# Latent-KV rotary attention followed by a top-2 mixture of eight experts

A Trainium2 kernel in raw Bass, and a series of changes to it. Each change is traced through the code, then its result is given.

`attention` runs all engines over batches of 256 tokens in a software pipeline: `run_steps` calls each engine's `step` with batches at offsets from -2 to 4, some steps unrolled and the rest in a `Fori` of `RING` = 3 batches per trip. Buffers have one, two or three slots, and hand-written semaphores order every producer and consumer, with thresholds computed from `b.idx` or `b.turn`. The tensor engine fills PSUM, the scalar engine applies `Exp` and copies results out, the vector engine does maxima, splits, rope products and the layer norm, and GpSimd does masks, rope sums and `pow`. `experts` then scatters token rows into per-expert areas through the two-slot `staged` buffer, runs the expert tiles with a ring of `XRING` = 6, and combines two weighted outputs per token with a final layer norm in groups of `GT` = 4 tiles.

## The inputs

The reference program's inputs, by name, type and shape:

~~~text
L0_attn_x: float32 [32, 256, 128]
L0_attn_W_kv: float32 [128, 32]
L0_attn_g_kv: float32 [32]
L0_attn_W_kdec: float32 [32, 128]
L0_attn_W_vdec: float32 [32, 128]
L0_attn_W_q: float32 [128, 64]
L0_attn_W_qdec: float32 [64, 128]
L0_attn_W_krope: float32 [128, 512]
L0_attn_W_qrope: float32 [64, 512]
L0_attn_W_o: float32 [128, 128]
L0_ffn_gate_w: float32 [8, 128]
L0_ffn_w1: float32 [8, 128, 512]
L0_ffn_b1: float32 [8, 512]
L0_ffn_w2: float32 [8, 512, 128]
L0_ffn_b2: float32 [8, 128]
~~~

## The kernel

This version passes the check below. Parts that the changes do not touch are left out, as marked.

~~~python
import numpy as np
from contextlib import ExitStack
import concourse.bass as bass
from concourse import mybir
ALU = mybir.AluOpType
ACT = mybir.ActivationFunctionType
AX = mybir.AxisListType
F32 = mybir.dt.float32
F16 = mybir.dt.float16
BF16 = mybir.dt.bfloat16
I32 = mybir.dt.int32
P = 128
C = 128
T = 256
RB = T // P
H = 16
DC = 8
DR = 32
QR = 64
KR = 32
NG = 4
SROWS = 3 * (DR + DC)
MROW = SROWS
MSCALE = 32768.0
RING = 3
UNITS = 12
STACK = 8 * 16
NLOADS = 23
NCONSTS = 12
E = 8
HID = 512
HC = HID // P
ROWS = RB * P
ROWLEN = C + 4
GT = 4
XRING = 6
def route_tiles(n):
    return 2 * n // ROWS + E
def room(n):
    return n + ROWS
class Batch:
    def __init__(self, idx, turn, slot, par):
        self.idx, self.turn, self.slot, self.par = idx, turn, slot, par
def wait(eng, sem, value):
    if isinstance(value, int) and value <= 0:
        return
    eng.wait_ge(sem, value)
def counts(eng, *values):
    return [v if isinstance(v, int) else eng.to_reg(v) for v in values]
def run_steps(eng, nb, step, back=-2, ahead=4, ring=RING):
    def fixed(t):
        def at(d):
            b = t + d
            return Batch(b, b // ring, b % ring, b % 2) if 0 <= b < nb else None
        return at
    first = 2
    turns = (nb - ahead - first) // ring
    for t in range(-ahead, first):
        step(fixed(t))
    if turns > 0:
        with eng.Fori(0, turns) as i:
            for q in range(ring):
                def at(d):
                    k = first + q + d
                    return Batch(i * ring + k, i + k // ring, k % ring, k % 2)
                step(at)
    for t in range(first + max(turns, 0) * ring, nb - back):
        step(fixed(t))
def attention(nc, logits, x, W_kv, g_kv, W_kdec, W_vdec, W_q, W_qdec, W_krope, W_qrope, W_o, gate_wT, cos_t, sin_t, x1_dram, scratch):
    NB = x.shape[0]
    SCALE = float(DC + DR) ** -0.5
    with ExitStack() as ctx:
        def sb(name, shape, dt):
            return ctx.enter_context(nc.sbuf_tensor(name, shape, dt))
        def psum(name, shape, dt):
            return ctx.enter_context(nc.psum_tensor(name, shape, dt))
        def sem(name):
            return ctx.enter_context(nc.semaphore(name))
# ... lines 79 to 206 left out
        with nc.Block() as block:
# ... lines 208 to 213 left out
            def _(sp):
# ... lines 215 to 244 left out
                def step(at):
                    if b := at(4):
                        wait(sp, x_lo_made, b.idx - RING + 1)
                        sp.dma_start(x_in[:, b.slot], rows(b)(x)).then_inc(x_loaded[b.slot], 16)
                    if b := at(0):
                        wait(sp, resid_made, b.idx - RING + 1)
                        sp.dma_start(x_res[:, b.slot], rows(b)(x)).then_inc(res_loaded[b.slot], 16)
                    if b := at(0):
                        wait(sp, neg_maxT_copied, b.idx + 1)
                        sp.dma_start(q_stack[MROW:MROW + 1, b.slot], neg_maxT[:, b.slot]).then_inc(max_row_in[b.slot], 16)
                    if b := at(-2):
                        wait(sp, x1_made, 2 * b.idx + 2)
                        sp.dma_start(rows(b)(x1_dram), x1[:, b.slot]).then_inc(x1_stored[b.slot], 16)
                    if b := at(2):
                        wait(sp, exp_in, UNITS * (b.idx - RING + 1))
                        wait(sp, consts_made, NCONSTS)
                        wait(sp, parked[b.slot], 32 * (b.turn + 1))
                        stack(b, 0, k_stack, 0, 0, 2)
                        stack(b, 1, q_stack, 0, 0, 1)
                        stack(b, 1, q_stack, 1, 0, 2)
                        stack(b, 0, k_stack, 2, 0, 1)
                    if b := at(3):
                        wait(sp, stacked[b.slot], STACK * b.turn)
                        wait(sp, r_hi_made, 4 * b.idx + 2)
                        wait(sp, k_lo_made, 2 * b.idx + 2)
                        wait(sp, c_lo_made, b.idx + 1)
                        park(b, 0)
                        wait(sp, r_hi_made, 4 * b.idx + 4)
                        wait(sp, q_lo_made, 2 * b.idx + 2)
                        park(b, 1)
# ... lines 275 to 278 left out
            def _(pool):
                g = nc.gpsimd
                n = [0]
                def made(ins):
                    ins.then_inc(consts_made, 1)
                    n[0] += 1
                made(g.memset(neghalf[:, :], -0.5))
# ... lines 286 to 288 left out
                made(g.memset(v_aug[:, :, :, :, :], 0.0))
                pool.wait_ge(consts_made, n[0])
                made(g.memset(k_stack[96:128, :, :, :], MSCALE))
                pool.wait_ge(consts_made, n[0])
                for m in (ident, ident16, identb):
                    made(g.affine_select(out=m[:, :], in_=m[:, :], compare_op=ALU.not_equal, fill=1.0,
# ... lines 295 to 299 left out
                def rope_sum_of(b, n):
                    s = n % 2
                    wait(pool, sin_done, 4 * b.idx + n + 1)
                    wait(pool, r_hi_made, 4 * b.idx + n - 1)
                    if n < 2:
                        wait(pool, q_lo_made, 2 * b.idx - 1 + n)
                    else:
                        wait(pool, k_lo_made, 2 * b.idx + n - 1)
                    g.tensor_tensor(rope_sum[:, s], rope_cos[:, s], rope_sin[:, s], ALU.add).then_inc(sum_done, 1)
                def k_lo(b, n):
                    wait(pool, r_hi_made, 4 * b.idx + n + 1)
                    if n == 0:
                        wait_parked(pool, b)
                    g.tensor_tensor(parts[:, 0, 1, 2 * n:2 * n + 2, :],
                                    rope_sum[:, n].rearrange("p (g t) -> p g t", g=2),
                                    parts[:, 0, 0, 2 * n:2 * n + 2, :], ALU.subtract).then_inc(k_lo_made, 1)
                def mask(b, a):
                    exps, = counts(pool, UNITS * b.idx + 3 * a + 3)
                    pool.wait_ge(consts_made, NCONSTS)
                    wait(pool, exp_done, exps)
                    for k, tile in enumerate((p0[:, 4 * a:4 * a + 4, 0:P], p1[:, 4 * a:4 * a + 4, :])):
                        ins = g.affine_select(out=tile, in_=tile, compare_op=ALU.is_ge, fill=fill0, base=0,
                                              pattern=[[0, 4], [1, P]], channel_multiplier=-1)
                        ins.then_inc(masked, 1)
                def rstd_kv_of(b):
                    reads, used = counts(pool, 4 * b.idx + 4, b.idx)
                    pool.wait_ge(consts_made, NCONSTS)
                    wait(pool, qkv_read, reads)
                    wait(pool, kvn_made, used)
                    g.tensor_scalar(ms[:, :], ssq[:, b.slot], 1.0 / KR, 1e-6, ALU.mult, ALU.add).then_inc(ms_made, 1)
                    wait(pool, ms_made, b.idx + 1)
                    g.tensor_tensor(rstd_kv[:, :], ms[:, :], neghalf[:, :], ALU.pow).then_inc(rstd_kv_made, 1)
                def x_lo(b):
                    wait(pool, x_hi_made, b.idx + 1)
                    g.tensor_tensor(x_split[:, 1], x_in[:, b.slot].rearrange("p r c -> p (r c)"), x_split[:, 0],
                                    ALU.subtract).then_inc(x_lo_made, 1)
                def rstd1_of(b):
                    variances, used = counts(pool, 2 * b.idx + 2, 2 * b.idx)
                    pool.wait_ge(consts_made, NCONSTS)
                    wait(pool, var_made, variances)
                    wait(pool, x1_made, used)
                    g.tensor_scalar(var_eps[:, :], mean_var[:, :, 1], 1e-5, None, ALU.add).then_inc(eps_added, 1)
                    wait(pool, eps_added, b.idx + 1)
                    g.tensor_tensor(rstd1[:, :], var_eps[:, :], neghalf[:, :], ALU.pow).then_inc(rstd1_made, 1)
                fill0 = g.to_reg(0.0)
                def step(at):
                    if b := at(3):
                        rstd_kv_of(b)
                    if b := at(-1):
                        mask(b, 2)
                    if b := at(3):
                        rope_sum_of(b, 0)
                        k_lo(b, 0)
                    if b := at(-1):
                        mask(b, 3)
                    if b := at(3):
                        rope_sum_of(b, 1)
                        k_lo(b, 1)
                    if b := at(4):
                        x_lo(b)
                    if b := at(0):
                        mask(b, 0)
                    if b := at(3):
                        rope_sum_of(b, 2)
                    if b := at(0):
                        mask(b, 1)
                    if b := at(3):
                        rope_sum_of(b, 3)
                    if b := at(-1):
                        rstd1_of(b)
                run_steps(pool, NB, step)
            @block.scalar
            def _(act):
# ... lines 373 to 382 left out
                def qkv_copy(b):
# ... lines 384 to 386 left out
                    for r in range(RB):
                        a.activation(sq_junk[:, r], pq[:, r, QR:QR + KR], ACT.Square,
                                     accum_out=ssq[:, b.slot, r:r + 1]).then_inc(qkv_read, 1)
                    copy(qkv[:, :, :], pq).then_inc(qkv_read, 1)
                    wait(act, splitT_ready, b.idx)
                    copy(qkv_split[:, :, 0, :], pq[:, :, 0:QR]).then_inc(qkv_read, 1)
                def splitT_copy(b):
                    act.wait_ge(splitT_ready, b.idx + 1)
                    copy(qkvT[:, b.slot].rearrange("p s t -> p (s t)"), f16_proj[:, 0:512]).then_inc(splitT_copied, 1)
                def c_hi_of(b):
                    act.wait_ge(content_ready, b.idx + 1)
                    wait_parked(act, b)
                    copy(parts[:, :, 0, NG], ps_proj[:, :].rearrange("p (s t) -> p s t", s=2)).then_inc(c_hi_made, 1)
                def v_copy(b):
                    act.wait_ge(v_ready, b.idx + 1)
                    copy(v_aug[:, b.slot, :, :, 0:DC].rearrange("p r h d -> p (r h) d"),
                         ps_proj[:, 0:RB * P].rearrange("p (n d) -> p n d", d=DC)).then_inc(v_copied, 1)
                def r_hi_of(b, n):
                    act.wait_ge(sum_done, b.idx * 4 + n + 1)
                    if n == 0:
                        wait_parked(act, b)
                    g = 2 * (n % 2)
                    copy(parts[:, n // 2, 0, g:g + 2, :].rearrange("p g t -> p (g t)"),
                         rope_sum[:, n % 2]).then_inc(r_hi_made, 1)
# ... lines 411 to 413 left out
                def exp(b, u):
                    act.wait_ge(exp_in, b.idx * UNITS + u + 1)
                    grp, r = u // 3, u % 3
                    if r == 0:
# ... lines 418 to 420 left out
                    else:
                        dst = p1[:, 4 * grp:4 * grp + 4, :].rearrange("p h t -> p (h t)")
                    a.activation(dst, ps_exp[:, u % 2], ACT.Exp, scale=SCALE).then_inc(exp_done, 1)
                def oT_copy(b, half):
                    act.wait_ge(pv_done, b.idx * 2 + half + 1)
                    if half == 0:
                        wait(act, o_ready, 2 * b.idx)
                    copy(oT[:, 2 * half:2 * half + 2, :].rearrange("p g t -> p (g t)"), ps_out[:, :]).then_inc(oT_copied, 1)
                def onT_copy(b):
                    act.wait_ge(onT_ready, b.idx + 1)
                    copy(onT[:, :], ps_out[:, 0:T]).then_inc(onT_copied, 1)
                def x1T_copy(b):
                    act.wait_ge(x1T_ready, b.idx + 1)
                    copy(x1T[:, :], ps_out[:, 0:T]).then_inc(x1T_copied, 1)
                def logits_copy(b):
                    act.wait_ge(logits_ready, b.idx + 1)
                    src = ps_out[:, 0:RB * 8].rearrange("p (r e) -> p r e", r=RB)
                    copy(logits[:, bass.ds(b.idx * RB, RB), :], src).then_inc(logits_copied, 1)
                def step(at):
                    for s in range(UNITS):
                        if b := at(-1 if s < 4 else 0):
                            exp(b, (s - 4) % UNITS)
                        if s == 1 and (b := at(0)):
                            neg_maxT_copy(b)
                        if s == 1 and (b := at(-2)):
                            x1T_copy(b)
                        if s == 2 and (b := at(3)):
                            splitT_copy(b)
                            r_hi_of(b, 0)
                        if s == 2 and (b := at(-2)):
                            logits_copy(b)
                        if s == 4 and (b := at(3)):
                            c_hi_of(b)
                        if s == 5 and (b := at(3)):
                            r_hi_of(b, 1)
                        if s == 5 and (b := at(-1)):
                            oT_copy(b, 1)
                        if s == 5 and (b := at(4)):
                            x_hi(b)
                        if s == 7 and (b := at(2)):
                            v_copy(b)
                        if s == 8 and (b := at(-1)):
                            onT_copy(b)
                        if s == 8 and (b := at(3)):
                            r_hi_of(b, 2)
                        if s == 9 and (b := at(4)):
                            xT_copy(b)
                        if s == 10 and (b := at(3)):
                            r_hi_of(b, 3)
                        if s == 11 and (b := at(0)):
                            oT_copy(b, 0)
                        if s == 11 and (b := at(4)):
                            qkv_copy(b)
                act.wait_ge(consts_made, NCONSTS)
                run_steps(act, NB, step)
            @block.vector
            def _(dve):
# ... lines 478 to 483 left out
                def by_dim(a):
                    return a.rearrange("p (h d) -> p d h", h=H)
                dve.wait_ge(const_in, 16 * NLOADS)
                v.tensor_copy(w_qkv[:, 0], raws[:, 0, 0:QR + KR]).then_inc(dve_step, 1)
                n[0] += 1
# ... lines 489 to 500 left out
                for k in range(2):
                    v.tensor_scalar(raws[:, 2 + k], raws[:, 2 + k], gk[:, 0:1], None, ALU.mult).then_inc(dve_step, 1)
                    n[0] += 1
                dve.wait_ge(dve_step, n[0])
# ... lines 505 to 541 left out
                def neg_max_of(b):
                    dve.wait_ge(max_done, b.idx * UNITS + UNITS)
                    wait(dve, neg_maxT_ready, b.idx)
                    v.tensor_scalar(neg_max[:, :, :].rearrange("p r h -> p (r h)"),
                                    row_max[:, :, :].rearrange("p r h -> p (r h)"), -1.0 / MSCALE, None,
                                    ALU.mult).then_inc(neg_max_made, 1)
                def splits(b):
                    dve.wait_ge(qkv_read, b.idx * 4 + 4)
                    wait(dve, splitT_ready, b.idx)
                    v.tensor_tensor(qkv_split[:, :, 1, :], qkv[:, :, 0:QR], qkv_split[:, :, 0, :],
                                    ALU.subtract).then_inc(split_made, 1)
                    dve.wait_ge(rstd_kv_made, b.idx + 1)
                    v.tensor_tensor(kvn[:, :, :], qkv[:, :, QR:QR + KR],
                                    rstd_kv[:, :].unsqueeze(2).broadcast_to([P, RB, KR]),
                                    ALU.mult).then_inc(kvn_made, 1)
                    dve.wait_ge(kvn_made, b.idx + 1)
                    twice = kvn[:, :, :].unsqueeze(2).broadcast_to([P, RB, 2, KR])
                    v.tensor_copy(qkv_split[:, :, 2:4, 0:KR], twice).then_inc(kv_hi_made, 1)
# ... lines 560 to 566 left out
                def rope(b, n):
                    s = n % 2
                    for sem_in, bank, table, dst, done in ((rope_a, 0, cos_sb, rope_cos, cos_done),
                                                           (rope_b, 1, sin_sb, rope_sin, sin_done)):
                        dve.wait_ge(sem_in, b.idx * 4 + n + 1)
                        wait(dve, sum_done, 4 * b.idx + n - 1)
                        v.tensor_tensor(dst[:, s].rearrange("p (g t) -> p g t", g=2),
                                        ps_rope[:, bank].rearrange("p (g t) -> p g t", g=2),
                                        table[:, :].unsqueeze(1).broadcast_to([P, 2, T]), ALU.mult).then_inc(done, 1)
# ... lines 576 to 587 left out
                def resid_of(b):
                    dve.wait_ge(attn_ready, b.idx + 1)
                    dve.wait_ge(res_loaded[b.slot], b.turn * 16 + 16)
                    v.tensor_tensor(resid[:, :, :].rearrange("p r c -> p (r c)"), ps_out[:, 0:RB * C],
                                    x_res[:, b.slot].rearrange("p r c -> p (r c)"), ALU.add).then_inc(resid_made, 1)
                    dve.wait_ge(resid_made, b.idx + 1)
                    for r in range(RB):
                        v.bn_stats(stats[:, r], resid[:, r]).then_inc(stats_made, 1)
                    halves, = counts(dve, b.idx * 2 + 2)
                    dve.wait_ge(const_in, 16 * NLOADS)
                    dve.wait_ge(stats_made, halves)
                    for r in range(RB):
                        v.bn_aggr(mean_var[:, r], stats[:, r]).then_inc(var_made, 1)
                def x1_of(b):
                    dve.wait_ge(rstd1_made, b.idx + 1)
                    if isinstance(b.idx, int):
                        wait(dve, x1_stored[b.slot], 16 * (b.idx // RING))
                    else:
                        dve.wait_ge(x1_stored[b.slot], b.turn * 16)
                    for r in range(RB):
                        v.tensor_scalar(x1[:, b.slot, r], resid[:, r], mean_var[:, r, 0:1], rstd1[:, r:r + 1],
                                        ALU.subtract, ALU.mult).then_inc(x1_made, 1)
                def step(at):
                    for s in range(UNITS):
                        if b := at(1):
                            max_of(b, s)
                        if s == 0 and (b := at(-2)):
                            x1_of(b)
                        if s == 0 and (b := at(3)):
                            splits(b)
                        if s == 1 and (b := at(3)):
                            rope(b, 0)
                        if s == 4 and (b := at(3)):
                            rope(b, 1)
                        if s == 5 and (b := at(3)):
                            c_lo_of(b)
                        if s == 7 and (b := at(-1)):
                            norm(b, 0)
                        if s == 7 and (b := at(3)):
                            rope(b, 2)
                        if s == 8 and (b := at(-1)):
                            norm(b, 1)
                        if s == 9 and (b := at(3)):
                            q_lo(b, 0)
                            rope(b, 3)
                        if s == 10 and (b := at(-1)):
                            resid_of(b)
                        if s == 11 and (b := at(3)):
                            q_lo(b, 1)
                        if s == 11 and (b := at(1)):
                            neg_max_of(b)
                run_steps(dve, NB, step)
            @block.tensor
            def _(pe):
                t = nc.tensor
                pe.wait_ge(consts_made, NCONSTS)
                pe.wait_ge(weights_made, 38)
                pe.wait_ge(const_in, 16 * NLOADS)
                def group(out, terms, sem_done=None):
                    for k, (l, r) in enumerate(terms):
                        ins = t.matmul(out, l, r, start=(k == 0), stop=(k == len(terms) - 1))
# ... lines 649 to 695 left out
                def rope(b, n):
                    side = n // 2
                    if side:
                        pe.wait_ge(splitT_copied, b.idx + 1)
                    for sw, read, done in ((0, cos_done, rope_a), (1, sin_done, rope_b)):
                        wait(pe, read, 4 * b.idx + n)
                        for k in range(2):
                            g = 2 * (n % 2) + k
                            hi, lo = (w_rope[:, side, sw, m, g] for m in range(2))
                            if side == 0:
                                xh, xl = xT[:, b.slot, 0], xT[:, b.slot, 1]
                                terms = [(hi, xh), (hi, xl), (lo, xh)]
                            else:
                                terms = [(hi, qkvT[:, b.slot, 0]), (lo, qkvT[:, b.slot, 0])]
                            ins = group(ps_rope[:, sw, k * T:(k + 1) * T], terms)
                        ins.then_inc(done, 1)
# ... lines 712 to 733 left out
                def scores_exp(b, u):
# ... lines 735 to 748 left out
                    ins.then_inc(exp_in, 1)
                def pv(b, half):
                    pe.wait_ge(masked, b.idx * 8 + 4 * half + 4)
                    if half == 0:
                        wait(pe, resid_made, b.idx)
                    else:
                        wait(pe, logits_copied, b.idx)
                        pe.wait_ge(oT_copied, b.idx * 2 + 1)
                    for k in range(2):
                        for j in range(4):
                            h = 4 * (2 * half + k) + j
                            out = ps_out[32 * j:32 * j + 32, k * T:(k + 1) * T]
                            t.matmul(out, v_aug[:, b.slot, 0, h], p0[:, h, :], start=True, stop=False, skip_group_check=True)
                        for j in range(4):
                            h = 4 * (2 * half + k) + j
                            out = ps_out[32 * j:32 * j + 32, k * T:(k + 1) * T]
                            ins = t.matmul(out[:, P:T], v_aug[:, b.slot, 1, h], p1[:, h, :], start=False, stop=True,
                                           skip_group_check=True)
                    ins.then_inc(pv_done, 1)
                def o_of(b, r):
                    if r == 0:
                        pe.wait_ge(oT_copied, b.idx * 2 + 2)
                    else:
                        pe.wait_ge(norm_done, b.idx * 2 + 1)
                    for g in range(NG):
                        ins = t.transpose(ps_out[:, g * P:(g + 1) * P], oT[:, g, r * P:(r + 1) * P], ident[:, :])
                    ins.then_inc(o_ready, 1)
                def onT_of(b):
                    pe.wait_ge(norm_done, b.idx * 2 + 2)
                    for r in range(RB):
                        ins = t.transpose(ps_out[:, r * P:(r + 1) * P], on[:, r].rearrange("p h d -> p (h d)"), ident[:, :])
                    ins.then_inc(onT_ready, 1)
                def attn(b):
                    pe.wait_ge(onT_copied, b.idx + 1)
                    for r in range(RB):
                        ins = t.matmul(ps_out[:, r * C:(r + 1) * C], onT[:, r * P:(r + 1) * P], wo[:, :], start=True, stop=True)
                    ins.then_inc(attn_ready, 1)
                def x1T_of(b, more):
                    pe.wait_ge(x1_made, b.idx * 2 + 2)
                    if more:
                        pe.wait_ge(oT_copied, b.idx * 2 + 3)
                    for r in range(RB):
                        ins = t.transpose(ps_out[:, r * P:(r + 1) * P], x1[:, b.slot, r], ident[:, :])
                    ins.then_inc(x1T_ready, 1)
                def logits_of(b):
                    pe.wait_ge(x1T_copied, b.idx + 1)
                    for r in range(RB):
                        ins = t.matmul(ps_out[:, r * 8:(r + 1) * 8], x1T[:, r * P:(r + 1) * P], gate_t[:, :],
                                       start=True, stop=True)
                    ins.then_inc(logits_ready, 1)
                def step(at):
                    for s in range(UNITS):
                        if b := at(1):
                            scores_max(b, s)
                        if b := at(-1 if s < 4 else 0):
                            scores_exp(b, (s - 4) % UNITS)
                        if s == 0 and (b := at(3)):
                            rope(b, 0)
                        if s == 1 and (b := at(0)):
                            neg_maxT_of(b, at(3) is not None)
                        if s == 1 and (b := at(-2)):
                            x1T_of(b, at(-1) is not None)
                        if s == 2 and (b := at(3)):
                            splitT_of(b)
                        if s == 2 and (b := at(-2)):
                            logits_of(b)
                        if s == 3 and (b := at(3)):
                            rope(b, 1)
                        if s == 4 and (b := at(3)):
                            content(b)
                        if s == 5 and (b := at(-1)):
                            pv(b, 1)
                        if s == 6 and (b := at(3)):
                            rope(b, 2)
                        if s == 6 and (b := at(-1)):
                            o_of(b, 0)
                        if s == 7 and (b := at(-1)):
                            o_of(b, 1)
                        if s == 7 and (b := at(2)):
                            v_of(b, at(3) is not None)
                        if s == 8 and (b := at(3)):
                            rope(b, 3)
                        if s == 8 and (b := at(-1)):
                            onT_of(b)
                        if s == 9 and (b := at(-1)):
                            attn(b)
                        if s == 9 and (b := at(4)):
                            xT_of(b)
                        if s == 11 and (b := at(0)):
                            pv(b, 0)
                        if s == 11 and (b := at(4)):
                            qkv_of(b)
                run_steps(pe, NB, step)
def experts(nc, logits, x1_dram, xs_dram, y_dram, out, w1, b1T, w2, b2):
    N = x1_dram.shape[0] * x1_dram.shape[1]
    NT = N // P
    NR = route_tiles(N)
    NGRP = NT // GT
    with ExitStack() as ctx:
        def sb(name, shape, dt):
            return ctx.enter_context(nc.sbuf_tensor(name, shape, dt))
        def psum(name, shape, dt):
            return ctx.enter_context(nc.psum_tensor(name, shape, dt))
        def sem(name):
            return ctx.enter_context(nc.semaphore(name))
# ... lines 854 to 899 left out
        hid = sb("hid", [P, 2, HC, ROWS], F32)
        ys = sb("ys", [P, XRING, RB, C], F32)
        y0 = sb("y0", [P, 2, GT, C], F32)
        y1 = sb("y1", [P, 2, GT, C], F32)
        xr = sb("xr", [P, 2, GT, C], F32)
        z = sb("z", [P, 2, GT, C], F32)
        zst = sb("zst", [P, 2, GT, 6], F32)
        zmv = sb("zmv", [P, 2, GT, 2], F32)
        zve = sb("zve", [P, GT], F32)
        zr = sb("zr", [P, 2, GT], F32)
        zb = sb("zb", [P, 2, GT], F32)
        zo = sb("zo", [P, 2, GT, C], F32)
        ps_t = psum("ps_t", [P, 512], F32)
# ... lines 913 to 949 left out
        out_rows = out.rearrange("b t c -> (b t) c")
        def tiles_at(a, first, n):
            return a[bass.ds(first * P, n * P), :].rearrange("(n p) c -> p n c", p=P)
        def rows_at(a, row):
            return a[bass.ds(row, ROWS), :].rearrange("(r p) c -> p r c", p=P)
        with nc.Block() as block:
            @block.sync
            def _(sp):
# ... lines 958 to 963 left out
                sp.wait_ge(fill_ready, 1)
                for e in range(E):
                    row = sp.value_load(fill_row[0:1, e:e + 1], min_val=0, max_val=E * room(N))
                    sp.dma_start(rows_at(xs_dram, row), filling[:, e * RB:(e + 1) * RB]).then_inc(filled, 16)
                sp.dma_start(xs_dram[E * room(N):].rearrange("(r p) c -> p r c", p=P),
                             filling[:, E * RB:]).then_inc(filled, 16)
                with sp.Fori(0, NGRP // 2) as i:
                    for s in range(2):
                        sp.wait_ge(scattered[s], i * (2 * GT * 16))
                        for k in range(2):
                            sp.dma_start(staged[:, s, k, :, 0:C], tiles_at(x1_rows, (i * 2 + s) * GT, GT)
                                         ).then_inc(staged_in[s], 16)
                for s in range(2):
                    sp.wait_ge(scattered[s], NGRP // 2 * 2 * GT * 16)
                def step(at):
                    if b := at(3):
                        wait(sp, y_out[b.slot], 16 * RB * b.turn)
                        row = sp.value_load(row_of[0:1, bass.ds(b.idx, 1)], min_val=0, max_val=E * (room(N) + ROWS) - ROWS)
                        sp.dma_start(xs[:, b.slot], rows_at(xs_dram, row)).then_inc(xs_in[b.slot], 16)
# ... lines 983 to 987 left out
                def load(s, n):
                    if not (isinstance(n, int) and n < 2):
                        sp.wait_ge(z_made, (n - 2) * (2 * GT) + 2 * GT)
                    for dst, rows_ in ((y0, y_dram[0:N]), (y1, y_dram[N:2 * N]), (xr, x1_rows)):
                        sp.dma_start(dst[:, s], tiles_at(rows_, n * GT, GT)).then_inc(comb_in[s], 16)
                def store(s, n):
                    sp.wait_ge(zo_made, n * GT + GT)
                    sp.dma_start(tiles_at(out_rows, n * GT, GT), zo[:, s]).then_inc(stored[s], 16)
                for s in range(2):
                    load(s, s)
# ... lines 998 to 1003 left out
                for s in range(2):
                    sp.wait_ge(stored[s], NGRP // 2 * 16)
            @block.gpsimd
            def _(pool):
# ... lines 1008 to 1015 left out
                g.memset(filling[:, :, :], 0.0).then_inc(made, 1)
                g.memset(staged[:, :, :, :, C:ROWLEN].rearrange("p s k n a -> p (s k n) a"), 0.0).then_inc(made, 1)
                g.iota(first_row[:, :], pattern=[[room(N), E]], base=0, channel_multiplier=0,
                       allow_small_or_imprecise_dtypes=True).then_inc(made, 1)
# ... lines 1020 to 1025 left out
                g.affine_select(out=r_ident16[:, :], in_=r_ident16[:, :], compare_op=ALU.not_equal, fill=1.0, base=0,
                                pattern=[[-1, P]], channel_multiplier=1).then_inc(made, 1)
                g.affine_select(out=below[:, :], in_=below[:, :], compare_op=ALU.is_gt, fill=0.0, base=0,
                                pattern=[[1, P]], channel_multiplier=-1).then_inc(made, 1)
                with pool.Fori(0, NGRP // 2) as i:
                    for s in range(2):
                        rows_in, indices = counts(pool, i * 32 + 32, i * 4 + (2 * s + 2))
                        pool.wait_ge(made, 14)
                        pool.wait_ge(staged_in[s], rows_in)
                        pool.wait_ge(index_made, indices)
                        for k in range(2):
                            for n in range(GT):
                                g.indirect_dma_start(
                                    out=xs_dram, out_offset=bass.IndirectOffsetOnAxis(ap=index[:, s, k, n:n + 1], axis=0),
                                    in_=staged[:, s, k, n], in_offset=None).then_inc(scattered[s], 16)
                def step(at):
                    if b := at(-1):
                        products, = counts(pool, b.idx + 1)
                        pool.wait_ge(made, 14)
                        pool.wait_ge(y_made, products)
                        for r in range(RB):
                            g.indirect_dma_start(
                                out=y_dram,
                                out_offset=bass.IndirectOffsetOnAxis(ap=xs[:, b.slot, r, C:C + 1].bitcast(I32), axis=0),
                                in_=ys[:, b.slot, r], in_offset=None).then_inc(y_out[b.slot], 16)
                run_steps(pool, NR, step, -1, 3, XRING)
                def rstd(s, n):
                    variances, powers = counts(pool, n * GT + GT, n)
                    pool.wait_ge(made, 14)
                    pool.wait_ge(zmv_made, variances)
                    wait(pool, zr_made, powers)
                    g.tensor_scalar(zve[:, :], zmv[:, s, :, 1], 1e-5, None, ALU.add).then_inc(zve_made, 1)
                    pool.wait_ge(zve_made, n + 1)
                    if not (isinstance(n, int) and n < 2):
                        pool.wait_ge(zo_made, n * GT - GT)
                    g.tensor_tensor(zr[:, s], zve[:, :], r_neghalf[:, :], ALU.pow).then_inc(zr_made, 1)
                for s in range(2):
                    rstd(s, s)
# ... lines 1064 to 1078 left out
                def step(at):
                    if b := at(1):
                        act.wait_ge(xsT_ready, b.idx + 1)
                        a.activation(xsT[:, b.par].rearrange("p s t -> p (s t)"), t16[:, 0:2 * ROWS],
                                     ACT.Copy).then_inc(xsT_copied, 1)
                    if b := at(0):
                        e = act.value_load(expert_of[0:1, bass.ds(b.idx, 1)], min_val=0, max_val=E - 1)
                        for c in range(HC):
                            if c % 2 == 0:
                                act.wait_ge(hid_ready, b.idx * 2 + (c // 2 + 1))
                            if c == 0:
                                wait(act, y_ready, b.idx - 1)
                            a.activation(hid[:, b.par, c], ps_h[:, b.par, c // 2, (c % 2) * ROWS:(c % 2 + 1) * ROWS],
                                         ACT.Gelu, bias=b1_sb[:, bass.ds(e * HC + c, 1)]).then_inc(gelu_done, 1)
                    if b := at(2):
                        xs_hi(b)
# ... lines 1095 to 1109 left out
            def _(dve):
# ... lines 1111 to 1173 left out
                link(v.tensor_tensor(passed[:, :, :], passed[:, :, :],
                                     spare[:, :].unsqueeze(1).broadcast_to([P, NR, E]), ALU.mult))
                link(v.tensor_reduce(row_f[:, :], passed[:, :, :], AX.X, ALU.add))
                link(v.tensor_tensor(row_f[:, :], row_f[:, :], tile_row[:, :], ALU.add))
                v.tensor_copy(row_of[:, :], row_f[:, :]).then_inc(routed, 1)
                v.tensor_scalar(expert_of[:, :], expert_f[:, :], float(E - 1), None, ALU.min).then_inc(routed, 1)
                def stage(s, nn, i):
                    if i is not None:
                        dve.wait_ge(scattered[s], i * (2 * GT * 16))
                    v.tensor_copy(index[:, s], slot[:, :, bass.ds(nn * GT, GT)]).then_inc(index_made, 1)
                    v.tensor_copy(staged[:, s, :, :, C].bitcast(I32), ids[:, :, bass.ds(nn * GT, GT)]).then_inc(index_made, 1)
                with dve.Fori(0, NGRP // 2) as i:
                    for s in range(2):
                        stage(s, i * 2 + s, i)
                dve.wait_ge(w1_hi, 1)
                for e in range(E):
                    v.tensor_tensor(w1_split[:, e, 1], w1_raw[:, e], w1_split[:, e, 0], ALU.subtract).then_inc(w1_lo, 1)
                def step(at):
                    if b := at(2):
                        dve.wait_ge(xs_hi_made, b.idx + 1)
                        v.tensor_tensor(xs_split[:, 1], xs[:, b.slot, :, 0:C], xs_split[:, 0],
                                        ALU.subtract).then_inc(xs_lo_made, 1)
                    if b := at(-1):
                        e = dve.value_load(expert_of[0:1, bass.ds(b.idx, 1)], min_val=0, max_val=E - 1)
                        dve.wait_ge(y_ready, b.idx + 1)
                        wait(dve, y_out[b.slot], b.turn * (16 * RB))
                        bias = b2_sb[:, bass.ds(e, 1), :].broadcast_to([P, RB, C])
                        v.tensor_tensor(ys[:, b.slot], ps_y[:, b.par, 0:RB * C].rearrange("p (r c) -> p r c", r=RB),
                                        bias, ALU.add).then_inc(y_made, 1)
                dve.wait_ge(w_in, 16 * 4)
                run_steps(dve, NR, step, -1, 3, XRING)
                def combine(s, nn, turn):
                    dve.wait_ge(comb_in[s], turn * 48 + 48)
                    if not (isinstance(nn, int) and nn < 2):
                        dve.wait_ge(zo_made, nn * GT - GT)
                    for k in range(GT):
                        v.scalar_tensor_tensor(out=z[:, s, k], in0=y0[:, s, k], scalar=top_w[:, 0, bass.ds(nn * GT + k, 1)],
                                               in1=xr[:, s, k], op0=ALU.mult, op1=ALU.add).then_inc(z_made, 1)
                    dve.wait_ge(z_made, nn * (2 * GT) + GT)
                    for k in range(GT):
                        v.scalar_tensor_tensor(out=z[:, s, k], in0=y1[:, s, k], scalar=top_w[:, 1, bass.ds(nn * GT + k, 1)],
                                               in1=z[:, s, k], op0=ALU.mult, op1=ALU.add).then_inc(z_made, 1)
                    dve.wait_ge(z_made, nn * (2 * GT) + 2 * GT)
                    for k in range(GT):
                        v.bn_stats(zst[:, s, k], z[:, s, k]).then_inc(zst_made, 1)
                    blocks, = counts(dve, nn * GT + GT)
                    dve.wait_ge(made, 14)
                    dve.wait_ge(zst_made, blocks)
                    for k in range(GT):
                        v.bn_aggr(zmv[:, s, k], zst[:, s, k]).then_inc(zmv_made, 1)
                def shift(s, nn):
                    dve.wait_ge(zr_made, nn + 1)
                    v.scalar_tensor_tensor(out=zb[:, s], in0=zmv[:, s, :, 0], scalar=-1.0, in1=zr[:, s],
                                           op0=ALU.mult, op1=ALU.mult).then_inc(zb_made, 1)
                combine(0, 0, 0)
                combine(1, 1, 0)
# ... lines 1230 to 1236 left out
            def _(pe):
# ... lines 1238 to 1247 left out
                def step(at):
# ... lines 1249 to 1269 left out
                    if b := at(-1):
                        e = pe.value_load(expert_of[0:1, bass.ds(b.idx, 1)], min_val=0, max_val=E - 1)
                        pe.wait_ge(gelu_done, b.idx * HC + HC)
                        wait(pe, y_made, b.idx - 1)
                        for r in range(RB):
                            for c in range(HC):
# ... lines 1276 to 1280 left out
def program(nc, x, W_kv, g_kv, W_kdec, W_vdec, W_q, W_qdec, W_krope, W_qrope, W_o, gate_wT, w1, b1T, w2, b2,
            cos_t, sin_t, x1_dram, scratch, xs_dram, y_dram, out):
    with nc.sbuf_tensor("logits", [P, RB * x.shape[0], E], F32) as logits:
# ... lines 1284 to 1293 left out
def kernel(**inputs):
# ... lines 1295 to 1305 left out
    args = [nc.dram_tensor(name, a.shape, F32, kind="ExternalInput").ap() for name, a in arrays.items()]
    n = given["x"].shape[0] * T
    for name, shape, dtype in (("x1_dram", given["x"].shape, F32),
# ... lines 1309 to 1311 left out
        args.append(nc.dram_tensor(name, shape, dtype, kind="Internal").ap())
    args.append(nc.dram_tensor("out", given["x"].shape, F32, kind="ExternalOutput").ap())
# ... lines 1314 to 1316 left out
~~~

## The check

Each version is built for the chip and then run in the instruction-level simulator with its race detector on. The run must end, and the outputs must be finite and agree with the reference within bounds. A version can fail by a data race (a PSUM bank conflict among them), a semaphore race, a deadlock, NaN or inf, wrong values, a read of memory that it has not written, or a refusal by the build. The simulator fills memory that was never written with NaN and refuses most reads of bytes that still belong to an earlier tile.

## Change 1, to the kernel above

~~~diff
--- before.py
+++ after.py
@@ -322,10 +322,8 @@
                                               pattern=[[0, 4], [1, P]], channel_multiplier=-1)
                         ins.then_inc(masked, 1)
                 def rstd_kv_of(b):
-                    reads, used = counts(pool, 4 * b.idx + 4, b.idx)
-                    pool.wait_ge(consts_made, NCONSTS)
-                    wait(pool, qkv_read, reads)
-                    wait(pool, kvn_made, used)
+                    wait(pool, qkv_read, 4 * b.idx + 4)
+                    wait(pool, kvn_made, b.idx)
                     g.tensor_scalar(ms[:, :], ssq[:, b.slot], 1.0 / KR, 1e-6, ALU.mult, ALU.add).then_inc(ms_made, 1)
                     wait(pool, ms_made, b.idx + 1)
                     g.tensor_tensor(rstd_kv[:, :], ms[:, :], neghalf[:, :], ALU.pow).then_inc(rstd_kv_made, 1)
@@ -334,10 +332,8 @@
                     g.tensor_tensor(x_split[:, 1], x_in[:, b.slot].rearrange("p r c -> p (r c)"), x_split[:, 0],
                                     ALU.subtract).then_inc(x_lo_made, 1)
                 def rstd1_of(b):
-                    variances, used = counts(pool, 2 * b.idx + 2, 2 * b.idx)
-                    pool.wait_ge(consts_made, NCONSTS)
-                    wait(pool, var_made, variances)
-                    wait(pool, x1_made, used)
+                    wait(pool, var_made, 2 * b.idx + 2)
+                    wait(pool, x1_made, 2 * b.idx)
                     g.tensor_scalar(var_eps[:, :], mean_var[:, :, 1], 1e-5, None, ALU.add).then_inc(eps_added, 1)
                     wait(pool, eps_added, b.idx + 1)
                     g.tensor_tensor(rstd1[:, :], var_eps[:, :], neghalf[:, :], ALU.pow).then_inc(rstd1_made, 1)
~~~

The change removes the `counts` registers and the `consts_made` wait from `rstd_kv_of` and `rstd1_of`, passing each threshold to `wait` as an expression. Two things are to be checked: whether the memset of `neghalf` is complete before either `pow` reads it, and whether the `qkv_read`, `kvn_made`, `var_made` and `x1_made` thresholds still equal the counts due for each batch.

In the GpSimd setup `made(g.memset(neghalf[:, :], -0.5))` adds one to `consts_made` and one to `n[0]`. Behind the `v_aug` memset the same queue stops at `pool.wait_ge(consts_made, n[0])`, which asks for one increment per `made` call so far, the one of `neghalf` included. Both `pow` instructions are issued later, from `run_steps`, so the memset is complete before either reads it.

`qkv_copy` adds four to `qkv_read` per batch: two `ACT.Square`, the `qkv` copy and the `qkv_split` copy, matching `4 * b.idx + 4`. `kvn_made` grows by one per batch, so `b.idx` covers the previous read of `rstd_kv`; that multiply waited on `rstd_kv_made`, so the `pow` reading `ms` is over too.

With `RB` = 2, `bn_aggr` gives `var_made` two per batch and `x1_of` gives `x1_made` two, matching `2 * b.idx + 2` and `2 * b.idx`. The latter frees `rstd1`, and through `rstd1_made` also `var_eps`. For batch 0 the zero thresholds return early from `wait`. All four counts are those due.

Verdict: it passes the check.

Result: the version passed the check.

## Change 2, to the kernel above

~~~diff
--- before.py
+++ after.py
@@ -967,12 +967,15 @@
                     sp.dma_start(rows_at(xs_dram, row), filling[:, e * RB:(e + 1) * RB]).then_inc(filled, 16)
                 sp.dma_start(xs_dram[E * room(N):].rearrange("(r p) c -> p r c", p=P),
                              filling[:, E * RB:]).then_inc(filled, 16)
-                with sp.Fori(0, NGRP // 2) as i:
+                def stage_x1(s, n):
+                    for k in range(2):
+                        sp.dma_start(staged[:, s, k, :, 0:C], tiles_at(x1_rows, n * GT, GT)).then_inc(staged_in[s], 16)
+                for s in range(2):
+                    stage_x1(s, s)
+                with sp.Fori(1, NGRP // 2) as i:
                     for s in range(2):
                         sp.wait_ge(scattered[s], i * (2 * GT * 16))
-                        for k in range(2):
-                            sp.dma_start(staged[:, s, k, :, 0:C], tiles_at(x1_rows, (i * 2 + s) * GT, GT)
-                                         ).then_inc(staged_in[s], 16)
+                        stage_x1(s, i * 2 + s)
                 for s in range(2):
                     sp.wait_ge(scattered[s], NGRP // 2 * 2 * GT * 16)
                 def step(at):
~~~

The change moves the first pass of the `staged` loads out of the sync engine's loop, issues it without a `scattered` wait, and starts the loop at 1. Two things are to be checked: whether columns `0:C` of `staged` are free to be written when the first two loads issue, and whether each loop pass waits for the scatters that last read its `staged` slot.

In the old loop the wait of pass 0 was `sp.wait_ge(scattered[s], i * (2 * GT * 16))` with `i` = 0, a threshold of zero that held nothing back. The only readers of `staged` are the scatters, and those of slot `s` wait for `staged_in[s]` at 32. The two loads of `stage_x1(s, s)` supply exactly these 2 × 16, so no scatter can come before them. The GpSimd memset covers `C:ROWLEN` and the vector engine writes column `C`, so neither touches `0:C`. The columns are free for the first loads.

One pass issues 2 × `GT` = 8 scatters per slot, each adding 16, so 128. Pass `i` waits for `i` × 128, all scatters of passes 0 to `i - 1`. Scatters of pass `i` cannot fill that count early, because they wait for `staged_in[s]` at `i * 32 + 32`, and the earlier loads gave only `i` × 32.

The peeled calls stage groups 0 and 1, and the loop stages `i * 2 + s` from group 2 on. The totals stay `NGRP // 2` passes per slot, which the final wait expects.

Verdict: it passes the check.

Result: the version passed the check.

## Change 3, to the kernel above

~~~diff
--- before.py
+++ after.py
@@ -314,9 +314,7 @@
                                     rope_sum[:, n].rearrange("p (g t) -> p g t", g=2),
                                     parts[:, 0, 0, 2 * n:2 * n + 2, :], ALU.subtract).then_inc(k_lo_made, 1)
                 def mask(b, a):
-                    exps, = counts(pool, UNITS * b.idx + 3 * a + 3)
-                    pool.wait_ge(consts_made, NCONSTS)
-                    wait(pool, exp_done, exps)
+                    wait(pool, exp_done, UNITS * b.idx + 3 * a + 3)
                     for k, tile in enumerate((p0[:, 4 * a:4 * a + 4, 0:P], p1[:, 4 * a:4 * a + 4, :])):
                         ins = g.affine_select(out=tile, in_=tile, compare_op=ALU.is_ge, fill=fill0, base=0,
                                               pattern=[[0, 4], [1, P]], channel_multiplier=-1)
~~~

The change removes the `counts` register and the `consts_made` wait from `mask`, leaving one `exp_done` wait whose threshold is an expression. Two things are to be checked: whether everything that `mask` needs from the setup counted by `consts_made` is ordered before it by other waits, and whether the `exp_done` threshold covers all three exponentials that write the masked parts of `p0` and `p1`.

`mask` touches `p0`, `p1` and `fill0`. `fill0` is a GpSimd register set by `g.to_reg(0.0)` ahead of `run_steps` and not counted by `consts_made`. The tiles come from `exp` on the scalar engine, whose queue passes `act.wait_ge(consts_made, NCONSTS)` just before `run_steps(act, NB, step)`. Every increment of `exp_done` therefore comes after all twelve setup instructions. The smallest threshold in `mask` is 3, for batch 0 and `a` = 0, so the wait is never skipped and carries the setup's order with it.

Per step the scalar engine issues units 8 to 11 of the batch at -1 and then units 0 to 7 of the batch at 0, so each batch's units run 0 to 11 in order. The Trainium skill, "PSUM — Partial Sum Buffer", states that the ScalarE queue is strict FIFO. `exp` takes `grp, r = u // 3, u % 3`, so group `a` is units `3a` to `3a + 2`. Unit `3a + 2` is increment `UNITS * b.idx + 3 * a + 3`, exactly the threshold. All three exponentials are over when either `affine_select` starts.

Verdict: it passes the check.

Result: the version passed the check.

## Change 4, on top of change 2

~~~diff
--- before.py
+++ after.py
@@ -53,7 +53,7 @@
             b = t + d
             return Batch(b, b // ring, b % ring, b % 2) if 0 <= b < nb else None
         return at
-    first = 2
+    first = ring - back
     turns = (nb - ahead - first) // ring
     for t in range(-ahead, first):
         step(fixed(t))
@@ -1180,14 +1180,15 @@
                 link(v.tensor_tensor(row_f[:, :], row_f[:, :], tile_row[:, :], ALU.add))
                 v.tensor_copy(row_of[:, :], row_f[:, :]).then_inc(routed, 1)
                 v.tensor_scalar(expert_of[:, :], expert_f[:, :], float(E - 1), None, ALU.min).then_inc(routed, 1)
-                def stage(s, nn, i):
-                    if i is not None:
-                        dve.wait_ge(scattered[s], i * (2 * GT * 16))
+                def stage(s, nn):
                     v.tensor_copy(index[:, s], slot[:, :, bass.ds(nn * GT, GT)]).then_inc(index_made, 1)
                     v.tensor_copy(staged[:, s, :, :, C].bitcast(I32), ids[:, :, bass.ds(nn * GT, GT)]).then_inc(index_made, 1)
-                with dve.Fori(0, NGRP // 2) as i:
+                for s in range(2):
+                    stage(s, s)
+                with dve.Fori(1, NGRP // 2) as i:
                     for s in range(2):
-                        stage(s, i * 2 + s, i)
+                        dve.wait_ge(scattered[s], i * (2 * GT * 16))
+                        stage(s, i * 2 + s)
                 dve.wait_ge(w1_hi, 1)
                 for e in range(E):
                     v.tensor_tensor(w1_split[:, e, 1], w1_raw[:, e], w1_split[:, e, 0], ALU.subtract).then_inc(w1_lo, 1)
~~~

The change sets `first` in `run_steps` to `ring - back` and peels the first pass of the vector engine's `stage` loop, leaving the `scattered` wait inside the loop only. Two things are to be checked: whether the peeled steps and the loop together visit every batch once with the right slot and turn, and whether `index` and `staged` are free whenever `stage` writes them.

With `first = ring - back`, `attention` gets 3 + 2 = 5 and `experts` 6 + 1 = 7. Fixed steps run from `-ahead` to `first - 1`, the loop takes `turns * ring` steps from `first`, and the tail resumes at `first + max(turns, 0) * ring`. The step numbers are consecutive, so each offset meets each batch once.

Inside the loop `k = first + q + d` is at least `ring`, and the batch is `i * ring + k`. Its slot `k % ring` and turn `i + k // ring` equal the batch number modulo and divided by `ring`; in `experts` the ring is even, so `k % 2` is right too. `turns` rounds down, so the highest batch is at most `nb - 1`.

The peeled `stage(s, s)` drops a wait whose threshold was 0 × 128. The scatters reading slot `s` need `index_made` at 2 or 4, which these calls supply, so none can precede them. Later passes wait for `i` × 8 × 16 on `scattered[s]`, every earlier scatter of that slot, before `index` and `staged` are rewritten.

Verdict: it passes the check.

Result: the version passed the check.

## Change 5, on top of change 4

~~~diff
--- before.py
+++ after.py
@@ -53,7 +53,7 @@
             b = t + d
             return Batch(b, b // ring, b % ring, b % 2) if 0 <= b < nb else None
         return at
-    first = ring - back
+    first = 2
     turns = (nb - ahead - first) // ring
     for t in range(-ahead, first):
         step(fixed(t))
@@ -806,36 +806,36 @@
                             rope(b, 0)
                         if s == 1 and (b := at(0)):
                             neg_maxT_of(b, at(3) is not None)
-                        if s == 1 and (b := at(-2)):
-                            x1T_of(b, at(-1) is not None)
                         if s == 2 and (b := at(3)):
                             splitT_of(b)
-                        if s == 2 and (b := at(-2)):
-                            logits_of(b)
+                        if s == 2 and (b := at(-1)):
+                            pv(b, 0)
                         if s == 3 and (b := at(3)):
                             rope(b, 1)
+                        if s == 4 and (b := at(-2)):
+                            x1T_of(b, at(-1) is not None)
                         if s == 4 and (b := at(3)):
                             content(b)
-                        if s == 5 and (b := at(-1)):
-                            pv(b, 1)
+                        if s == 5 and (b := at(-2)):
+                            logits_of(b)
                         if s == 6 and (b := at(3)):
                             rope(b, 2)
                         if s == 6 and (b := at(-1)):
+                            pv(b, 1)
+                        if s == 7 and (b := at(-1)):
                             o_of(b, 0)
-                        if s == 7 and (b := at(-1)):
-                            o_of(b, 1)
                         if s == 7 and (b := at(2)):
                             v_of(b, at(3) is not None)
-                        if s == 8 and (b := at(3)):
+                        if s == 9 and (b := at(3)):
                             rope(b, 3)
-                        if s == 8 and (b := at(-1)):
-                            onT_of(b)
                         if s == 9 and (b := at(-1)):
-                            attn(b)
+                            o_of(b, 1)
                         if s == 9 and (b := at(4)):
                             xT_of(b)
-                        if s == 11 and (b := at(0)):
-                            pv(b, 0)
+                        if s == 10 and (b := at(-1)):
+                            onT_of(b)
+                        if s == 11 and (b := at(-1)):
+                            attn(b)
                         if s == 11 and (b := at(4)):
                             qkv_of(b)
                 run_steps(pe, NB, step)
~~~

The change sets `first` back to 2 and reorders the tensor engine's `attention` step, moving `pv`, `x1T_of`, `logits_of`, `o_of`, `onT_of`, `attn` and `rope(b, 3)` to later points. Two things are to be checked: whether the tensor engine's new order and the scalar engine's unchanged order leave no cycle of waits, and whether each `ps_out` result is read before the next write.

The scalar step is unchanged: in step 0 at s = 11 it issues `oT_copy(b, 0)` for batch 0 and behind it `qkv_copy(b)` for batch 4. The first waits for `pv_done` at 1. The tensor engine used to issue `pv(0, 0)` in step 0 at s = 11; now it stands in step 1 at s = 2, behind `splitT_of(b)` for batch 4.

`splitT_of(4)` transposes that batch's `qkv_split`: `qkv_copy` writes its plane 0, and `splits(4)` writes the others after `qkv_read` reaches 20. Batches 0 to 3 bring `qkv_read` to 16, and the last four increments belong to `qkv_copy(4)`. So the scalar engine waits for `pv(0, 0)`, the tensor engine cannot reach it before batch 4's split exists, and that split waits for a copy queued behind `oT_copy(0, 0)`. The circle is closed.

The `ps_out` guards themselves fit the new sequence: `x1T_of` waits for `oT_copied`, `logits_of` for `x1T_copied`, `pv(b, 1)` for `logits_copied`, and `attn` for `onT_copied`. They do not help, because the first `pv` is never issued.

Verdict: it deadlocks.

Result: the version deadlocked.

~~~text
DeadlockException: Deadlock detected!
simulate(): machine quiescent with 24 timeline(s) still parked — deadlock:
  core 0 I-1332: parked on SemWait { wait: SyncWait { sync_type: semaphore, id: 153, ant_name: Some("pv_done"), wait_mode: sem_ge_imm, wait_value: Some(1), wait_reg: None }, receive_overhead_ns: 8 }
  core 0 I-1334: parked on DeviceAcquire { device: Engine { engine: Activation, component: WAIT_STAGE }, role: OTHER, parts: DeviceParts { mask: 65535, mode: 0 } }
  core 0 I-148: parked on SemWait { wait: SyncWait { sync_type: semaphore, id: 146, ant_name: Some("neg_maxT_copied"), wait_mode: sem_ge_imm, wait_value: Some(2), wait_reg: None }, receive_overhead_ns: 0 }
[cut]
~~~

## Change 6, to the kernel above

~~~diff
--- before.py
+++ after.py
@@ -347,18 +347,21 @@
                         rstd_kv_of(b)
                     if b := at(-1):
                         mask(b, 2)
+                    if b := at(-2):
+                        rstd1_of(b)
                     if b := at(3):
                         rope_sum_of(b, 0)
-                        k_lo(b, 0)
                     if b := at(-1):
                         mask(b, 3)
                     if b := at(3):
+                        k_lo(b, 0)
                         rope_sum_of(b, 1)
-                        k_lo(b, 1)
                     if b := at(4):
                         x_lo(b)
                     if b := at(0):
                         mask(b, 0)
+                    if b := at(3):
+                        k_lo(b, 1)
                     if b := at(3):
                         rope_sum_of(b, 2)
                     if b := at(0):
@@ -438,31 +441,34 @@
                     copy(logits[:, bass.ds(b.idx * RB, RB), :], src).then_inc(logits_copied, 1)
                 def step(at):
                     for s in range(UNITS):
+                        if s == 3 and (b := at(-1)):
+                            oT_copy(b, 0)
+                        if s == 5 and (b := at(-2)):
+                            x1T_copy(b)
+                        if s == 5 and (b := at(3)):
+                            c_hi_of(b)
+                        if s == 6 and (b := at(-2)):
+                            logits_copy(b)
+                        if s == 7 and (b := at(-1)):
+                            oT_copy(b, 1)
+                        if s == 11 and (b := at(-1)):
+                            onT_copy(b)
                         if b := at(-1 if s < 4 else 0):
                             exp(b, (s - 4) % UNITS)
                         if s == 1 and (b := at(0)):
                             neg_maxT_copy(b)
-                        if s == 1 and (b := at(-2)):
-                            x1T_copy(b)
                         if s == 2 and (b := at(3)):
                             splitT_copy(b)
+                        if s == 0 and (b := at(2)):
+                            r_hi_of(b, 3)
+                        if s == 4 and (b := at(3)):
                             r_hi_of(b, 0)
-                        if s == 2 and (b := at(-2)):
-                            logits_copy(b)
-                        if s == 4 and (b := at(3)):
-                            c_hi_of(b)
-                        if s == 5 and (b := at(3)):
+                        if s == 7 and (b := at(3)):
                             r_hi_of(b, 1)
-                        if s == 5 and (b := at(-1)):
-                            oT_copy(b, 1)
                         if s == 5 and (b := at(4)):
                             x_hi(b)
                         if s == 7 and (b := at(2)):
                             v_copy(b)
-                        if s == 8 and (b := at(-1)):
-                            onT_copy(b)
-                        if s == 8 and (b := at(3)):
-                            r_hi_of(b, 2)
                         if s == 9 and (b := at(4)):
                             xT_copy(b)
                         if s == 10 and (b := at(3)):
~~~

The change reorders the GpSimd step of `attention` and rearranges the scalar engine's copies and `r_hi_of` calls around `exp`, leaving the tensor engine's step as it was. Two things are to be checked: whether the scalar step issues every `r_hi_of(b, n)` and `oT_copy(b, half)` exactly once per batch, and whether the three engines' orders leave no cycle of waits.

For the batch at 3 the scalar step now calls `r_hi_of` with n = 0 at s = 4, n = 1 at s = 7 and n = 3 at s = 10; for the batch at 2 it calls `r_hi_of(b, 3)` again at s = 0. No call has n = 2. `oT_copy(b, 0)` is doubled as well, at s = 3 and still at s = 11. So neither `r_hi_of` nor `oT_copy` keeps one call per batch for every argument.

In step -3 batch 0 brings `r_hi_made` to 2. The scalar engine then parks in `r_hi_of(0, 3)`, waiting for `sum_done` at 4. The fourth increment is `rope_sum_of(0, 3)`, which waits for `sin_done` at 4. That is the vector engine's `rope(0, 3)`, issued at s = 9 behind `q_lo(0, 0)`. `q_lo(0, 0)` needs the query high half that n = 2 would leave in `parts`, the third `r_hi_made`. Only the parked `r_hi_of(0, 3)` could add a third, so the circle closes; the tensor engine joins it in `rope(1, 0)`, waiting for `cos_done` at 4.

GpSimd's second `rstd1_of` per batch is a further fault, but it first runs in step 2.

Verdict: it deadlocks.

Result: the version deadlocked.

~~~text
DeadlockException: Deadlock detected!
simulate(): machine quiescent with 31 timeline(s) still parked — deadlock:
  core 0 I-1296: parked on SemWait { wait: SyncWait { sync_type: semaphore, id: 132, ant_name: Some("sum_done"), wait_mode: sem_ge_imm, wait_value: Some(4), wait_reg: None }, receive_overhead_ns: 8 }
  core 0 I-1298: parked on DeviceAcquire { device: Engine { engine: Activation, component: WAIT_STAGE }, role: OTHER, parts: DeviceParts { mask: 65535, mode: 0 } }
  core 0 I-2366: parked on SemWait { wait: SyncWait { sync_type: semaphore, id: 133, ant_name: Some("r_hi_made"), wait_mode: sem_ge_imm, wait_value: Some(3), wait_reg: None }, receive_overhead_ns: 7 }
  core 0 I-2368: parked on DeviceAcquire { device: Engine { engine: DVE, component: WAIT_STAGE }, role: OTHER, parts: DeviceParts { mask: 65535, mode: 0 } }
[cut]
~~~

## Change 7, to the kernel above

~~~diff
--- before.py
+++ after.py
@@ -593,9 +593,7 @@
                     dve.wait_ge(resid_made, b.idx + 1)
                     for r in range(RB):
                         v.bn_stats(stats[:, r], resid[:, r]).then_inc(stats_made, 1)
-                    halves, = counts(dve, b.idx * 2 + 2)
-                    dve.wait_ge(const_in, 16 * NLOADS)
-                    dve.wait_ge(stats_made, halves)
+                    dve.wait_ge(stats_made, b.idx * 2 + 2)
                     for r in range(RB):
                         v.bn_aggr(mean_var[:, r], stats[:, r]).then_inc(var_made, 1)
                 def x1_of(b):
~~~

The change removes the `counts` register and the `const_in` wait from `resid_of`, leaving a `stats_made` wait whose threshold is an expression. Two things are to be checked: whether both `bn_stats` results of the batch are in `stats` before `bn_aggr` reads them, and whether an earlier vector-engine wait already orders everything that `const_in` guards.

`resid_of` issues `v.bn_stats(stats[:, r], resid[:, r])` for r = 0 and 1, each adding one to `stats_made`. Batches 0 to `b - 1` leave the count at `2 * b.idx`, and no later batch's `bn_stats` is issued before this wait. `dve.wait_ge(stats_made, b.idx * 2 + 2)` therefore passes only with both results of this batch in `stats`. The removed register held the same `b.idx * 2 + 2`; the expression serves fixed batches as an integer and looped batches through `b.idx`. Both `bn_aggr` stand behind it.

`const_in` guards the constant loads, 16 × `NLOADS` = 16 × 23 = 368. The vector queue passes `dve.wait_ge(const_in, 16 * NLOADS)` once already, before `v.tensor_copy(w_qkv[:, 0], raws[:, 0, 0:QR + KR])`, which reads a loaded weight. `run_steps(dve, NB, step)` comes after that on the same queue, and the semaphore only rises, so the same threshold inside `resid_of` was met before every call. `bn_aggr` itself reads only `stats` and writes `mean_var`. Dropping the second wait leaves every order in place.

Verdict: it passes the check.

Result: the version passed the check.
